# A change to a kernel

A Trainium2 kernel in raw Bass. Each change is traced through the code before it is run; then its result is given, and at the end why.

## The inputs

From the reference program:

~~~python
kernel_name = 'mk_perceiver_d1_seqx_r4_a92f51'
~~~

The reference program's inputs, by name, type and shape:

~~~text
x: float32 [8, 64, 256]
ctx_1024: float32 [8, 256, 256]
mask_BxS2_ik0: int32 [8, 256]
L0_xattn_q_w: float32 [256, 256]
L0_xattn_q_b: float32 [256]
L0_xattn_k_w: float32 [256, 256]
L0_xattn_k_b: float32 [256]
L0_xattn_v_w: float32 [256, 256]
L0_xattn_v_b: float32 [256]
L0_attn_Uq: float32 [8, 32, 32]
L0_attn_Vq: float32 [8, 32, 32]
L0_attn_bq: float32 [8, 32]
L0_attn_Uk: float32 [8, 32, 32]
L0_attn_Vk: float32 [8, 32, 32]
L0_attn_bk: float32 [8, 32]
L0_attn_Uv: float32 [8, 32, 32]
L0_attn_Vv: float32 [8, 32, 32]
L0_attn_bv: float32 [8, 32]
L0_ffn_rw1: float32 [256, 1024]
L0_ffn_rb1: float32 [1024]
L0_ffn_rw2: float32 [1024, 8]
L0_ffn_rb2: float32 [8]
L0_ffn_w1: float32 [8, 256, 1024]
L0_ffn_b1: float32 [8, 1024]
L0_ffn_w2: float32 [8, 1024, 256]
L0_ffn_b2: float32 [8, 256]
~~~

## The kernel

This version passes the check below. Parts that the changes do not touch are left out, as marked.

~~~python
from contextlib import ExitStack
import concourse.bass as bass
from concourse import mybir
F32 = mybir.dt.float32
F16 = mybir.dt.float16
BF16 = mybir.dt.bfloat16
I32 = mybir.dt.int32
U32 = mybir.dt.uint32
ALU = mybir.AluOpType
ACT = mybir.ActivationFunctionType
AX = mybir.AxisListType
P = 128
EPS = 1e-5
MASKED = -1e30
def perceiver_layer(nc, x, ctx_in, mask, q_w, q_b, k_w, k_b, v_w, v_b, Uq, Vq, bq, Uk, Vk, bk, Uv, Vv, bv,
                    rw1, rb1, rw2, rb2, w1, b1, w2, b2, out):
    B, SQ, D = x.shape
    SK = ctx_in.shape[1]
    XH = 16
    XD = D // XH
    H, DH, R = Uq.shape
    E, _, HID = w1.shape
    DC = D // P
    NT = B * SQ // P
    KT = B * SK // P
    HC = HID // P
    NTOK = B * SQ
    NU = B * DC
    PAIRS = P // XD // 2
    NBLK = 15
    WSCALE = 64.0
    NCHUNK = 1 + 2 * E
    STAGE = 3
    XSCALE = XD ** -0.5
    SSCALE = DH ** -0.5
    VW = XD + 1
    es = ExitStack()
    with es:
        def sb(name, shape, dt=F32):
            return es.enter_context(nc.sbuf_tensor(name, shape, dt))
        def sem(name):
            return es.enter_context(nc.semaphore(name))
# ... lines 43 to 52 left out
        before = sb("before", [P, P], F16)
        ones16 = sb("ones16", [P, P], F16)
        headmask = sb("headmask", [P, P // XD])
        blockmask = sb("blockmask", [P, P // DH])
        iota_f = sb("iota_f", [P, NBLK])
        slot_ids = sb("slot_ids", [P, NBLK * P], F16)
        ones_row = sb("ones_row", [1, P], BF16)
        NB = 4 * DC + HC + E * HC
# ... lines 61 to 63 left out
        b2_sb = sb("b2_sb", [E, D])
        stage = sb("stage", [P, STAGE, DC * HID])
        rw2_sb = sb("rw2_sb", [P, HC, E])
        rw2p = sb("rw2p", [P, 2, HC, E], F16)
# ... lines 68 to 73 left out
        gap = sb("gap", [P, NT])
        th = sb("th", [P, NT])
        p1 = sb("p1", [P, NT])
        p2 = sb("p2", [P, NT])
        pick = sb("pick", [P, 2, NT, E])
        picked = sb("picked", [P, NT, E], F16)
        we1 = sb("we1", [P, NT, E])
        we2 = sb("we2", [P, NT, E])
        we = sb("we", [P, NT, E])
        wep = sb("wep", [P, NT, E, 2], F16)
        weT = sb("weT", [E, NT, P])
        count = sb("count", [P, E])
        nblk = sb("nblk", [P, 3, E])
        nincl = sb("nincl", [P, E])
        first = sb("first", [P, E])
        gslot = sb("gslot", [P, NT, E])
        slot12 = sb("slot12", [P, 2, NT, E])
        slot = sb("slot", [P, 2, NT])
        owner3 = sb("owner3", [1, NBLK, E])
        owner_f = sb("owner_f", [1, NBLK])
        owner = sb("owner", [1, NBLK], I32)
        onehot = sb("onehot", [P, 3, NT, P], F16)
        onehotT = sb("onehotT", [P, 4, NTOK], F16)
        xg = sb("xg", [P, 2, 2, DC, P], F16)
        h32 = sb("h32", [P, 2, 4 * P])
        hp = sb("hp", [P, 2, 2, HC, P], F16)
        rw1p = hp[:, :, :, :, :].rearrange("p a l c n -> p (a l c n)").rearrange("p (l c n) -> p l c n", l=2, c=DC)
        wslot = sb("wslot", [P, NBLK])
        y32 = sb("y32", [P, 2, D])
        yp = sb("yp", [P, 2, 2, D], F16)
        attn = es.enter_context(ExitStack())
        def asb(name, shape, dt=F32):
            return attn.enter_context(nc.sbuf_tensor(name, shape, dt))
        ctx_ring = asb("ctx_ring", [P, 8, NTOK])
        ctx_sb = ctx_ring[:, 0:4].rearrange("p a n -> p (a n)").rearrange("p (g k d) -> p g k d", g=2, d=D)
        ctxT = ctx_ring[:, 4:8].rearrange("p (c g) n -> p c g n", g=2)
        wT = asb("wT", [P, 3, DC, D])
        wraw = asb("wraw", [P, 3, DC, D])
        uvbd = wraw[:, :, :, :].rearrange("p i c d -> p (i c d)").rearrange("p (i c d) -> p i c d", i=6, d=P)
        uT = asb("uT", [P, 3, DC, P])
        uv = asb("uv", [P, 6, DC, R])
# ... lines 115 to 128 left out
        prob = asb("prob", [P, 2, PAIRS, SK])
        mask_i = prob[0:1].rearrange("p u g k -> p (u g k)").bitcast(I32)
        pT_hi = asb("pT_hi", [P, 2, 2, PAIRS, P], F16)
        pT_lo = asb("pT_lo", [P, 2, 2, PAIRS, P], F16)
# ... lines 133 to 148 left out
        ps = es.enter_context(nc.psum_tensor("ps", [P, 8, 512], F32))
# ... lines 150 to 213 left out
        x3t_done = sem("x3t_done")
        x3t_hi_out = sem("x3t_hi_out")
        x3t_lo_out = sem("x3t_lo_out")
        x3p_ready = sem("x3p_ready")
        split_hi = sem("split_hi")
        split_lo = sem("split_lo")
        rw2_ready = sem("rw2_ready")
        r1_done = sem("r1_done")
        r1_act = sem("r1_act")
        r1_hi = sem("r1_hi")
        r1_lo = sem("r1_lo")
        lg_done = sem("lg_done")
        gap_ready = sem("gap_ready")
        th_ready = sem("th_ready")
        picked_ready = sem("picked_ready")
        rank_done = sem("rank_done")
        owner_ready = sem("owner_ready")
        we_ready = sem("we_ready")
        wet_done = sem("wet_done")
        wet_out = sem("wet_out")
        onehot_ready = sem("onehot_ready")
        xg_done = sem("xg_done")
        xg_out = sem("xg_out")
        turn_done = sem("turn_done")
        turn_out = sem("turn_out")
        h_done = sem("h_done")
        h_act = sem("h_act")
        h_hi = sem("h_hi")
        h_lo = sem("h_lo")
        y_done = sem("y_done")
        y_act = sem("y_act")
        y_pair = sem("y_pair")
        sum_done = sem("sum_done")
        out_ready = sem("out_ready")
        stored = sem("stored")
        block = es.enter_context(nc.Block())
        QB, KB, SQB, SKB, RB, EB = 0, DC, 2 * DC, 3 * DC, 4 * DC, 4 * DC + HC
        CONSTS = 17
        @block.sync
        def _(sp):
            sp.dma_start(xs[:, :, :], x.rearrange("(t b) s d -> (b s) t d", b=2)).then_inc(in_x, 16)
            for i, w in enumerate((q_w, k_w, v_w)):
                sp.dma_start(wraw[:, i], w.rearrange("(c p) d -> p c d", p=P)).then_inc(in_w[i], 16)
            rows = [(q_b, 0), (k_b, DC)]
            for a, r in rows:
                sp.dma_start(brow[r:r + DC, :], a.rearrange("(c p) -> c p", p=P)).then_inc(in_brow, 16)
            for a, r in ((bq, SQB), (bk, SKB)):
                sp.dma_start(brow[r:r + DC, :], a.rearrange("(c h) d -> c (h d)", c=DC)).then_inc(in_brow, 16)
            sp.dma_start(brow[RB:RB + HC, :], rb1.rearrange("(c p) -> c p", p=P)).then_inc(in_brow, 16)
            sp.dma_start(brow[EB:EB + E * HC, :], b1.rearrange("e (c p) -> (e c) p", p=P)).then_inc(in_brow, 16)
            sp.dma_start(mask_i[:, :], mask.rearrange("b k -> (b k)").unsqueeze(0)).then_inc(in_mask, 16)
            ctx_g = ctx_in.rearrange("b (k p) d -> p (b k) d", p=P)
            for n in range(2):
                sp.dma_start(ctx_sb[:, n], ctx_g[:, 4 * n:4 * n + 4]).then_inc(in_ctx[n], 16)
            for i, a in enumerate((Vq, Vk, Vv, Uq, Uk, Uv)):
                sp.dma_start(uv[:, i], a.rearrange("(c h) r d -> (h r) c d", c=DC)).then_inc(in_uv, 16)
            sp.dma_start(vb_all[:, :], v_b.partition_broadcast(P)).then_inc(in_vb, 16)
            sp.dma_start(bv_all[:, :], bv.rearrange("h d -> (h d)").partition_broadcast(P)).then_inc(in_misc, 16)
            sp.dma_start(rb2_all[:, :], rb2.partition_broadcast(P)).then_inc(in_misc, 16)
            sp.dma_start(b2_sb[:, :], b2).then_inc(in_misc, 16)
            sp.dma_start(rw2_sb[:, :, :], rw2.rearrange("(c p) e -> p c e", p=P)).then_inc(in_rw2, 16)
            for n in range(2, 4):
                sp.wait_ge(ct_done, 2 * (n - 1))
                sp.dma_start(ctx_sb[:, n % 2], ctx_g[:, 4 * n:4 * n + 4]).then_inc(in_ctx[n], 16)
            for k in range(NCHUNK):
                if k >= STAGE:
                    sp.wait_ge(split_lo, k - STAGE + 1)
                if k == 0:
                    src = rw1.rearrange("(c p) h -> p c h", p=P)
                else:
                    src = (w1, w2)[(k - 1) % 2][(k - 1) // 2].rearrange("(c p) h -> p c h", p=P)
                sp.dma_start(stage[:, k % STAGE, :].rearrange("p (c h) -> p c h", c=src.shape[1]),
                             src).then_inc(in_stage[k % STAGE], 16)
            out_v = out.rearrange("(t b) s d -> (b s) t d", b=2)
            for t in range(NT):
                sp.wait_ge(out_ready, t + 1)
                sp.dma_start(out_v[:, t], xn[:, t]).then_inc(stored, 16)
            sp.wait_ge(stored, 16 * NT)
        @block.gpsimd
        def _(pool):
            step = [0]
            def link(ins):
                step[0] += 1
                ins.then_inc(consts, 1)
                pool.wait_ge(consts, step[0])
            def norm_scale(n, t):
                pool.wait_ge(var_ready, n * NT + t + 1)
                pool.tensor_tensor(rstd[:, n, t:t + 1], vareps[:, n, t:t + 1], minus_half[:, t:t + 1],
                                   ALU.pow).then_inc(rstd_ready, 1)
            link(pool.memset(ident[:, :], 0.0))
            link(pool.affine_select(out=ident[:, :], in_=ident[:, :], compare_op=ALU.not_equal, fill=1.0,
                                    base=0, pattern=[[-1, P]], channel_multiplier=1))
            link(pool.memset(minus_half[:, :], -0.5))
            for t in range(NT):
                norm_scale(0, t)
            link(pool.memset(ones_row[:, :], 1.0))
            for m, width in ((headmask, XD), (blockmask, DH)):
                n = P // width
                link(pool.memset(m[:, :], 1.0))
                link(pool.affine_select(out=m[:, :], in_=m[:, :], compare_op=ALU.is_ge, fill=0.0,
                                        base=0, pattern=[[-width, n]], channel_multiplier=1))
                link(pool.affine_select(out=m[:, :], in_=m[:, :], compare_op=ALU.is_ge, fill=0.0,
                                        base=width - 1, pattern=[[width, n]], channel_multiplier=-1))
            link(pool.memset(v_hi[:, :, :, XD:VW], 1.0))
            link(pool.memset(v_lo[:, :, :, XD:VW], 0.0))
            link(pool.tensor_copy(ident16[:, :], ident[:, :]))
            link(pool.memset(ones16[:, :], 1.0))
            link(pool.affine_select(out=before[:, :], in_=ones16[:, :], compare_op=ALU.is_gt, fill=0.0,
                                    base=0, pattern=[[1, P]], channel_multiplier=-1))
            link(pool.iota(iota_f[:, :], pattern=[[1, NBLK]], base=0, channel_multiplier=0,
                           allow_small_or_imprecise_dtypes=True))
            link(pool.iota(slot_ids[:, :], pattern=[[1, NBLK * P]], base=0, channel_multiplier=0,
                           allow_small_or_imprecise_dtypes=True))
            assert step[0] == CONSTS
            pool.wait_ge(in_uv, 96)
            pool.wait_ge(wt_done, 3)
            for i in range(6):
                pool.tensor_tensor(uvbd[:, i].rearrange("p c (h r) -> p c h r", r=R),
                                   uv[:, i].unsqueeze(2).broadcast_to([P, DC, P // DH, R]),
                                   blockmask[:, :].unsqueeze(1).unsqueeze(3).broadcast_to([P, DC, P // DH, R]),
                                   ALU.mult).then_inc(bd_ready, 1)
            for n in (1, 2):
                for t in range(NT):
                    norm_scale(n, t)
            for t in range(NT):
                pool.wait_ge(xn_ready, 2 * NT + t + 1)
                pool.tensor_copy(x3p[:, 0, t, :], xn[:, t, :]).then_inc(x3p_ready, 1)
                pool.wait_ge(x3p_ready, 2 * t + 1)
                pool.tensor_tensor(x3p[:, 1, t, :], xn[:, t, :], x3p[:, 0, t, :], ALU.subtract).then_inc(x3p_ready, 1)
        @block.tensor
        def _(pe):
# ... lines 345 to 354 left out
            def turn_tiles(t, bank, done):
                for j in range(2):
                    pe.wait_ge(xn_ready, done[1] + t + j + 1)
                    for dc in range(DC):
                        m = pe.transpose(ps[:, bank, (dc * 2 + j) * P:(dc * 2 + j + 1) * P],
                                         xn[:, t + j, dc * P:(dc + 1) * P], ident[:, :])
                m.then_inc(done[0], 1)
# ... lines 362 to 370 left out
            def turn_context(n):
                pe.wait_ge(in_ctx[n], 16)
                if n:
                    pe.wait_ge(ct_out_d, n)
                    pe.wait_ge(ct_out_a, n)
                for j in range(2):
                    for i in range(2):
                        for dc in range(DC):
                            m = pe.transpose(ps[:, j, (dc * 2 + i) * P:(dc * 2 + i + 1) * P],
                                             ctx_sb[:, n % 2, 2 * j + i, dc * P:(dc + 1) * P], ident[:, :])
                    m.then_inc(ct_done, 1)
# ... lines 382 to 417 left out
            def scores(u):
# ... lines 419 to 425 left out
                if u >= 2:
                    pe.wait_ge(exp_ready, u - 1)
                for half in range(2):
                    bank = 2 * (u % 2) + half
                    pe.matmul(ps[:, bank, :], ones_row[:, :],
                              mask_row[:, b * SK:(b + 1) * SK].unsqueeze(1).broadcast_to([1, 2, SK]),
                              start=True, stop=False, skip_group_check=True)
                    for i in range(2):
                        pair = 2 * half + i
                        dst = ps[:, bank, i * SK:(i + 1) * SK]
                        lh = qbd_hi[:, c, b, 2 * pair:2 * pair + 2, :]
                        ll = qbd_lo[:, c, b, 2 * pair:2 * pair + 2, :]
                        keys = slice(b * SK, (b + 1) * SK)
                        pe.matmul(dst, ll, kT_hi[:, c, keys], start=False, stop=False, skip_group_check=True)
                        pe.matmul(dst, lh, kT_lo[:, c, keys], start=False, stop=False, skip_group_check=True)
                        m = pe.matmul(dst, lh, kT_hi[:, c, keys], start=False, stop=(i == 1),
                                      skip_group_check=True)
                m.then_inc(sc_done, 1)
            def turn_probs(u):
                pe.wait_ge(exp_ready, u + 1)
                for kt in range(2):
                    if u:
                        pe.wait_ge(pt_lo_out, 2 * (u - 1) + kt + 1)
                    else:
                        pe.wait_ge(v_lo_out, 8)
                    for pair in range(PAIRS):
                        m = pe.transpose(ps[:, 4 + kt, pair * P:(pair + 1) * P],
                                         prob[:, u % 2, pair, kt * P:(kt + 1) * P], ident[:, :])
                    m.then_inc(pt_done, 1)
            def times_values(u):
                b, c = divmod(u, DC)
                if u == 0:
                    pe.wait_ge(m_out, 1)
                if c == 0 and b >= 2:
                    pe.wait_ge(on_ready, b - 1)
                pe.wait_ge(pt_lo_out, 2 * u + 2)
# ... lines 462 to 482 left out
            def shift(t):
                for j in range(2):
                    b = 2 * t + j
                    pe.wait_ge(on_ready, b + 1)
                    for h2 in range(2):
                        dst = ps[64 * j:64 * j + 64, t, 0:D].rearrange(
                            "q (o h d) -> q o h d", h=2, d=XD)[:, :, h2, :]
                        m = pe.matmul(dst, ident[:, 64 * h2:64 * h2 + 64], on[:, b, :, :], start=True, stop=True)
                m.then_inc(sh_done, 1)
# ... lines 492 to 513 left out
            for t in range(NT):
                for k in range(8):
# ... lines 516 to 521 left out
                    kl = s_kl[:, c, b * SQ:(b + 1) * SQ]
                    pe.matmul(dst, ll, kh, start=True, stop=False)
                    pe.matmul(dst, lh, kl, start=False, stop=False)
                    m = pe.matmul(dst, lh, kh, start=False, stop=True)
                m.then_inc(ssc_done, 1)
            pe.wait_ge(sv_lo_out, 2)
            for t in range(NT):
# ... lines 529 to 540 left out
                for k in range(8):
# ... lines 542 to 545 left out
                    ph, pl = s_pTh[rows, t, k // 2, :], s_pTl[rows, t, k // 2, :]
                    pe.matmul(dst, pl, s_vh[rows, t, feats], start=True, stop=False)
                    pe.matmul(dst, ph, s_vl[rows, t, feats], start=False, stop=False)
                    m = pe.matmul(dst, ph, s_vh[rows, t, feats], start=False, stop=True)
                m.then_inc(spv_done, 1)
            for t in range(NT):
# ... lines 552 to 583 left out
                                      start=(n == 0), stop=(n == 3 * HC - 1))
                        n += 1
            m.then_inc(lg_done, 1)
            pe.wait_ge(picked_ready, 1)
            for t in range(NT):
                for k in range(t + 1):
                    pe.matmul(ps[:, 5, t * E:(t + 1) * E], (before if k == t else ones16)[:, :], picked[:, k, :],
                              start=(k == 0), stop=(k == t))
            for t in range(NT):
                m = pe.matmul(ps[:, 6, 0:E], ones16[:, :], picked[:, t, :], start=(t == 0), stop=(t == NT - 1))
            m.then_inc(rank_done, 1)
            pe.wait_ge(we_ready, 2)
            for t in range(NT):
                m = pe.transpose(ps[0:E, 7, t * P:(t + 1) * P], we[:, t, :], ident[:, :])
            m.then_inc(wet_done, 1)
            pe.wait_ge(wet_out, 1)
            for t in range(NT):
                pe.matmul(ps[:, t // 2, (t % 2) * D:(t % 2 + 1) * D], weT[:, t, :], b2_sb[:, :],
                          start=(t % 2 == 0), stop=False, skip_group_check=True)
            pe.wait_ge(owner_ready, 1)
            expert = [pe.value_load(owner[0:1, b:b + 1], min_val=0, max_val=E - 1) for b in range(NBLK)]
            turned = ps[:, 6, :].bitcast(F16)
            def gather(b):
                pe.wait_ge(onehot_ready, b + 1)
                if b:
                    pe.wait_ge(xg_out, b)
                    pe.wait_ge(turn_out, b)
                else:
                    pe.wait_ge(x3p_ready, 2 * NT)
                for l in range(2):
                    for dc in range(DC):
                        for t in range(NT):
                            m = pe.matmul(ps[:, 5, (l * DC + dc) * P:(l * DC + dc + 1) * P],
                                          x3p[:, l, t, dc * P:(dc + 1) * P], onehot[:, b % 3, t, :],
                                          start=(t == 0), stop=(t == NT - 1))
                m.then_inc(xg_done, 1)
                for t in range(NT):
                    pe.transpose(turned[:, t * P:(t + 1) * P], onehot[:, b % 3, t, :], ident16[:, :])
                for t in range(NT):
                    m = pe.matmul(ps[:, 6, 2 * P:2 * P + 2],
                                  onehot[:, b % 3, t, :], wep[:, t, bass.ds(expert[b], 1), :].rearrange("p e l -> p (e l)"),
                                  start=(t == 0), stop=(t == NT - 1))
                m.then_inc(turn_done, 1)
            def hidden(b):
                pe.wait_ge(xg_out, b + 1)
                pe.wait_ge(split_hi, 2 * min(b, E - 1) + 2)
                pe.wait_ge(split_lo, 2 * min(b, E - 1) + 2)
                for half in range(2):
                    if b:
                        pe.wait_ge(h_act, 2 * (b - 1) + half + 1)
                    for i in range(4):
                        hc = 4 * half + i
                        n = 0
                        for dc in range(DC):
                            for wl, xl in ((1, 0), (0, 1), (0, 0)):
                                w = wp[:, bass.ds(expert[b], 1), wl, dc * HID + hc * P:dc * HID + (hc + 1) * P]
                                m = pe.matmul(ps[:, 2 + half, i * P:(i + 1) * P], w.rearrange("p e n -> p (e n)"),
                                              xg[:, b % 2, xl, dc, :], start=(n == 0), stop=(n == 5))
                                n += 1
                    m.then_inc(h_done, 1)
            def output(b):
                pe.wait_ge(split_hi, 2 * min(b, E - 1) + 3)
                pe.wait_ge(split_lo, 2 * min(b, E - 1) + 3)
                if b:
                    pe.wait_ge(y_act, b)
                n = 0
                for hc in range(HC):
                    if hc % 4 == 0:
                        pe.wait_ge(h_lo, 2 * b + hc // 4 + 1)
                    for hl, wl in ((1, 0), (0, 1), (0, 0)):
                        w = wp[:, bass.ds(expert[b], 1), 2 + wl, hc * D:(hc + 1) * D]
                        m = pe.matmul(ps[:, 4, 0:D], hp[:, b % 2, hl, hc, :], w.rearrange("p e n -> p (e n)"),
                                      start=(n == 0), stop=(n == 3 * HC - 1))
                        n += 1
                m.then_inc(y_done, 1)
            def combine(b):
                pe.wait_ge(y_pair, b + 1)
                for t in range(NT):
                    for l in (1, 0):
                        m = pe.matmul(ps[:, t // 2, (t % 2) * D:(t % 2 + 1) * D], onehotT[:, b % 4, t * P:(t + 1) * P],
                                      yp[:, b % 2, l, :], start=False, stop=(b == NBLK - 1 and l == 0),
                                      skip_group_check=True)
                m.then_inc(sum_done, 1)
            gather(0)
            gather(1)
            hidden(0)
            for b in range(NBLK):
                if b + 2 < NBLK:
                    gather(b + 2)
                if b + 1 < NBLK:
                    hidden(b + 1)
                output(b)
                if b:
                    combine(b - 1)
            combine(NBLK - 1)
        @block.scalar
        def _(act):
            for i in range(2):
                act.wait_ge(xt_done, i + 1)
                act.copy(xnT[:, :, 2 * i * P:(2 * i + 2) * P], ps[:, 4 + i, :].rearrange("p (c n) -> p c n", c=DC)).then_inc(xt_out, 1)
            def split(k):
                act.wait_ge(in_stage[k % STAGE], 16 * (k // STAGE + 1))
                dst = rw1p[:, 0].rearrange("p c n -> p (c n)") if k == 0 else wp[:, (k - 1) // 2, 2 * ((k - 1) % 2), :]
                act.mul(dst, stage[:, k % STAGE, :], WSCALE).then_inc(split_hi, 1)
            def turned_context(n):
                act.wait_ge(ct_done, 2 * n + 2)
                if n >= 2:
                    act.wait_ge(v_done, 2 * (n - 1))
                act.copy(ctxT[:, :, n % 2, 2 * P:4 * P], ps[:, 1, :].rearrange("p (c n) -> p c n", c=DC)).then_inc(ct_out_a, 1)
            turned_context(0)
            for n in range(4):
                if n + 1 < 4:
                    turned_context(n + 1)
                for oc in range(DC):
                    act.wait_ge(k_done, DC * n + oc + 1)
# ... lines 699 to 709 left out
            def exps(u):
                act.wait_ge(max_ready, u + 1)
                if u >= 2:
                    act.wait_ge(pt_done, 2 * (u - 1))
                for pair in range(PAIRS):
                    m = act.activation(prob[:, u % 2, pair, :],
                                       ps[:, 2 * (u % 2) + pair // 2, (pair % 2) * SK:(pair % 2 + 1) * SK],
                                       ACT.Exp, bias=nmax[:, u, pair:pair + 1])
                m.then_inc(exp_ready, 1)
# ... lines 719 to 743 left out
                act.activation(s_sc[:, t], s_sc[:, t], ACT.Exp).then_inc(sexp_ready, 1)
            for t in range(NT):
                act.wait_ge(spt_done, t + 1)
                act.copy(s_pTh[:, t], ps[:, t % 2, :].rearrange("p (g q) -> p g q", g=4)).then_inc(spt_hi_out, 1)
            for i in range(2):
                act.wait_ge(x3t_done, i + 1)
                act.copy(x3T[:, 0, :, 2 * i * P:(2 * i + 2) * P],
                         ps[:, i, :].rearrange("p (c n) -> p c n", c=DC)).then_inc(x3t_hi_out, 1)
            for hc in range(HC):
                act.wait_ge(r1_done, hc + 1)
                if hc >= 2:
                    act.wait_ge(r1_lo, hc - 1)
                act.activation(h32[:, hc % 2, :], ps[:, 2 + hc % 2, :], ACT.Silu,
                               bias=biasT[:, RB + hc:RB + hc + 1], scale=1 / WSCALE).then_inc(r1_act, 1)
                if hc in (1, 3, 5):
                    split(5 + hc // 2)
            act.wait_ge(gap_ready, 1)
            act.activation(th[:, :], gap[:, :], ACT.Tanh, scale=0.5).then_inc(th_ready, 1)
            split(8)
            act.wait_ge(owner_ready, 1)
            expert = [act.value_load(owner[0:1, b:b + 1], min_val=0, max_val=E - 1) for b in range(NBLK)]
            def gathered(b):
                act.wait_ge(xg_done, b + 1)
                if b >= 2:
                    act.wait_ge(h_done, 2 * (b - 1))
                act.copy(xg[:, b % 2], ps[:, 5, :].rearrange("p (l c n) -> p l c n", l=2, c=DC)).then_inc(xg_out, 1)
            def hidden(b):
                for half in range(2):
                    act.wait_ge(h_done, 2 * b + half + 1)
                    if b:
                        act.wait_ge(h_lo, 2 * (b - 1) + half + 1)
                    for i in range(4):
                        bias = biasT[:, EB:EB + E * HC].rearrange("p (e c) -> p e c", c=HC)[
                            :, bass.ds(expert[b], 1), 4 * half + i]
                        m = act.activation(h32[:, half, i * P:(i + 1) * P], ps[:, 2 + half, i * P:(i + 1) * P],
                                           ACT.Silu, bias=bias, scale=1 / WSCALE)
                    m.then_inc(h_act, 1)
            def output(b):
                act.wait_ge(y_done, b + 1)
                act.wait_ge(turn_out, b + 1)
                if b >= 2:
                    act.wait_ge(y_pair, b - 1)
                act.mul(y32[:, b % 2, :], ps[:, 4, 0:D], wslot[:, b:b + 1]).then_inc(y_act, 1)
            gathered(0)
            gathered(1)
            hidden(0)
            for b in range(NBLK):
                if b + 2 < NBLK:
                    gathered(b + 2)
                if b + 1 < NBLK:
                    hidden(b + 1)
                output(b)
                if b < 4:
                    split(9 + 2 * b)
                    split(10 + 2 * b)
        @block.vector
        def _(dve):
            step = [0]
            def link(ins):
                step[0] += 1
                ins.then_inc(dve_step, 1)
                dve.wait_ge(dve_step, step[0])
            def norm_stats(n, t):
                link(dve.bn_stats(stats[:, n, t, :], xs[:, t, :]))
                link(dve.bn_aggr(mv[:, n, t, :], stats[:, n, t, :]))
                dve.tensor_scalar(vareps[:, n, t:t + 1], mv[:, n, t, 1:2], EPS, None, ALU.add).then_inc(var_ready, 1)
            def norm_apply(n, t):
                dve.wait_ge(rstd_ready, n * NT + t + 1)
                dve.tensor_scalar(xn[:, t, :], xs[:, t, :], mv[:, n, t, 0:1], rstd[:, n, t:t + 1],
                                  ALU.subtract, ALU.mult).then_inc(xn_ready, 1)
            dve.wait_ge(in_x, 16)
            for t in range(NT):
# ... lines 816 to 826 left out
            for oc in range(DC):
                dve.wait_ge(q_done, oc + 1)
                link(dve.tensor_scalar(q32[:, oc, :], ps[:, 6 + oc, :], biasT[:, QB + oc:QB + oc + 1], XSCALE,
                                       ALU.add, ALU.mult))
                link(dve.tensor_copy(qh[:, oc, :], q32[:, oc, :]))
                dve.tensor_tensor(ql[:, oc, :], q32[:, oc, :], qh[:, oc, :], ALU.subtract).then_inc(q_out, 1)
            dve.wait_ge(q_out, DC)
            dve.wait_ge(consts, 7)
            def spread_queries(oc, heads):
                for h in heads:
                    for src, dst in ((qh, qbd_hi), (ql, qbd_lo)):
                        m = dve.tensor_scalar(dst[:, oc, :, h, :], src[:, oc, :].rearrange("p (b q) -> p b q", b=B),
                                              headmask[:, h:h + 1], None, ALU.mult)
                return m
            def split(k):
                dve.wait_ge(split_hi, k + 1)
                if k == 0:
                    hi, lo = (rw1p[:, l].rearrange("p c n -> p (c n)") for l in range(2))
                else:
                    hi, lo = (wp[:, (k - 1) // 2, 2 * ((k - 1) % 2) + l, :] for l in range(2))
                dve.scalar_tensor_tensor(out=lo, in0=stage[:, k % STAGE, :], scalar=WSCALE, in1=hi,
                                         op0=ALU.mult, op1=ALU.subtract).then_inc(split_lo, 1)
            def turned_context(n):
                dve.wait_ge(ct_done, 2 * n + 1)
                if n >= 2:
                    dve.wait_ge(v_done, 2 * (n - 1))
                dve.tensor_copy(ctxT[:, :, n % 2, 0:2 * P], ps[:, 0, :].rearrange("p (c n) -> p c n", c=DC)).then_inc(ct_out_d, 1)
            turned_context(0)
            for n in range(4):
                if n + 1 < 4:
                    turned_context(n + 1)
                for oc in range(DC):
                    dve.wait_ge(k_hi_out, DC * n + oc + 1)
                    dve.scalar_tensor_tensor(out=kT_lo[:, oc, n * 512:(n + 1) * 512], in0=ps[:, 2 + oc, :],
                                             scalar=biasT[:, KB + oc:KB + oc + 1],
                                             in1=kT_hi[:, oc, n * 512:(n + 1) * 512],
                                             op0=ALU.add, op1=ALU.subtract).then_inc(k_lo_out, 1)
                for j in range(2):
                    dve.wait_ge(v_hi_out, 2 * n + j + 1)
                    t = 4 * n + 2 * j
                    dve.tensor_tensor(v_lo[:, t:t + 2, :, 0:XD],
                                      ps[:, 4 + j, :].rearrange("p (t h d) -> p t h d", t=2, d=XD),
                                      v_hi[:, t:t + 2, :, 0:XD], ALU.subtract).then_inc(v_lo_out, 1)
                half = range(4 * (n % 2), 4 * (n % 2) + 4)
                m = spread_queries(n // 2, half)
                if n % 2:
                    m.then_inc(qbd_ready, 1)
# ... lines 874 to 880 left out
            for t in range(NT):
                m = dve.tensor_tensor(xs[:, t, :], xs[:, t, :], vb_all[:, :], ALU.add)
            link(m)
            def maxima(u):
                dve.wait_ge(sc_done, u + 1)
                dve.tensor_reduce(nmax[:, u, :],
                                  ps[:, 2 * (u % 2):2 * (u % 2) + 2, :].rearrange("p a (i k) -> p (a i) k", i=2),
                                  AX.X, ALU.max, negate=True).then_inc(max_ready, 1)
            def normalise(b):
                dve.wait_ge(pv_done, DC * (b + 1))
                o = ps[:, 6 + b % 2, 0:DC * PAIRS * 2 * VW].rearrange("p (o h d) -> p o h d", h=2, d=VW)
                for h2 in range(2):
                    r = slice(64 * h2, 64 * h2 + 64)
                    m = dve.reciprocal(orec[r, b, :], o[r, :, h2, XD])
                link(m)
                for h2 in range(2):
                    r = slice(64 * h2, 64 * h2 + 64)
                    m = dve.tensor_tensor(on[r, b], o[r, :, h2, 0:XD],
                                          orec[r, b, :].unsqueeze(2).broadcast_to([64, DC * PAIRS, XD]), ALU.mult)
                m.then_inc(on_ready, 1)
            split(0)
            dve.wait_ge(in_rw2, 16)
            dve.tensor_scalar(rw2p[:, 0], rw2_sb[:, :, :], WSCALE, None, ALU.mult).then_inc(rw2_ready, 1)
            dve.wait_ge(rw2_ready, 1)
            dve.scalar_tensor_tensor(out=rw2p[:, 1], in0=rw2_sb[:, :, :], scalar=WSCALE, in1=rw2p[:, 0],
# ... lines 906 to 908 left out
            for u in range(NU):
                if u + 2 < NU:
                    maxima(u + 2)
                for kt in range(2):
                    dve.wait_ge(pt_hi_out, 2 * u + kt + 1)
                    dve.tensor_tensor(pT_lo[:, u % 2, kt], ps[:, 4 + kt, :].rearrange("p (g q) -> p g q", g=PAIRS),
                                      pT_hi[:, u % 2, kt], ALU.subtract).then_inc(pt_lo_out, 1)
                if u >= DC and u % DC == 0:
                    normalise(u // DC - 1)
                if u in (4, 6, 8, 10):
                    split(u // 2 - 1)
            normalise(B - 1)
            for t in range(NT):
                dve.wait_ge(sh_done, t + 1)
                m = dve.tensor_tensor(xs[:, t, :], ps[:, t, 0:D], xs[:, t, :], ALU.add)
                m.then_inc(x1_ready, 1)
                dve.wait_ge(x1_ready, t + 1)
# ... lines 926 to 929 left out
            for t in range(NT):
                m = dve.tensor_tensor(xs[:, t, :], xs[:, t, :], bv_all[:, :], ALU.add)
            link(m)
            dve.wait_ge(sq_done, 1)
            for oc in range(DC):
                link(dve.tensor_scalar(s_q32[:, oc, :], ps[:, 6 + oc, :], biasT[:, SQB + oc:SQB + oc + 1], SSCALE,
                                       ALU.add, ALU.mult))
            link(dve.tensor_copy(s_qh[:, :, :], s_q32[:, :, :]))
            link(dve.tensor_tensor(s_ql[:, :, :], s_q32[:, :, :], s_qh[:, :, :], ALU.subtract))
            for oc in range(DC):
                for h in range(P // DH):
                    for src, dst in ((s_qh, s_qbd_hi), (s_ql, s_qbd_lo)):
                        m = dve.tensor_scalar(dst[:, oc, :, h, :], src[:, oc, :].rearrange("p (b q) -> p b q", b=B),
                                              blockmask[:, h:h + 1], None, ALU.mult)
            m.then_inc(sqbd_ready, 1)
            dve.wait_ge(sk_hi_out, 1)
            for oc in range(DC):
                m = dve.scalar_tensor_tensor(out=s_kl[:, oc, :], in0=ps[:, 2 + oc, :],
                                             scalar=biasT[:, SKB + oc:SKB + oc + 1], in1=s_kh[:, oc, :],
                                             op0=ALU.add, op1=ALU.subtract)
            m.then_inc(sk_lo_out, 1)
            for i in range(2):
# ... lines 952 to 954 left out
            for t in range(NT):
                dve.wait_ge(ssc_done, t + 1)
                s = ps[:, 4 + t, :].rearrange("p (k q) -> p k q", k=8)
                link(dve.tensor_reduce(s_max[:, t, :], s, AX.X, ALU.max))
                dve.tensor_tensor(s_sc[:, t], s, s_max[:, t, :].unsqueeze(2).broadcast_to([P, 8, SQ]),
                                  ALU.subtract).then_inc(ssub_ready, 1)
            for t in range(NT):
                dve.wait_ge(sexp_ready, t + 1)
                link(dve.tensor_reduce(s_sum[:, t, :], s_sc[:, t], AX.X, ALU.add))
                link(dve.reciprocal(s_rec[:, t, :], s_sum[:, t, :]))
            for t in range(NT):
# ... lines 966 to 977 left out
            for t in range(NT):
                dve.wait_ge(ssh_done, t + 1)
                dve.tensor_tensor(xs[:, t, :], ps[:, 6 + t % 2, 0:D], xs[:, t, :], ALU.add).then_inc(x2_ready, 1)
                dve.wait_ge(x2_ready, t + 1)
                norm_stats(2, t)
# ... lines 983 to 997 left out
            link(dve.scalar_tensor_tensor(out=logit[:, :, :], in0=ps[:, 4, 0:NT * E].rearrange("p (t e) -> p t e", t=NT),
                                          scalar=1 / WSCALE, in1=rb2_all[:, :].unsqueeze(1).broadcast_to([P, NT, E]),
                                          op0=ALU.mult, op1=ALU.add))
            for t in range(NT):
                m = dve.max(top[:, t, :], logit[:, t, :])
# ... lines 1003 to 1012 left out
            link(m)
            dve.tensor_tensor(picked[:, :, :], pick[:, 0], pick[:, 1], ALU.add).then_inc(picked_ready, 1)
            dve.wait_ge(th_ready, 1)
            dve.tensor_scalar(p1[:, :], th[:, :], 0.5, 0.5, ALU.mult, ALU.add)
            link(dve.tensor_scalar(p2[:, :], th[:, :], -0.5, 0.5, ALU.mult, ALU.add))
            dve.tensor_tensor(we1[:, :, :], pick[:, 0], p1[:, :].unsqueeze(2).broadcast_to([P, NT, E]), ALU.mult)
            link(dve.tensor_tensor(we2[:, :, :], pick[:, 1], p2[:, :].unsqueeze(2).broadcast_to([P, NT, E]), ALU.mult))
            link(dve.tensor_tensor(we[:, :, :], we1[:, :, :], we2[:, :, :], ALU.add))
            dve.tensor_copy(wep[:, :, :, 0], we[:, :, :]).then_inc(we_ready, 1)
            dve.wait_ge(we_ready, 1)
            dve.tensor_tensor(wep[:, :, :, 1], we[:, :, :], wep[:, :, :, 0], ALU.subtract).then_inc(we_ready, 1)
            dve.wait_ge(rank_done, 1)
            link(dve.tensor_copy(count[:, :], ps[:, 6, 0:E]))
            link(dve.tensor_scalar(nblk[:, 0, :], count[:, :], float(P), 1.0, ALU.is_gt, ALU.add))
            link(dve.scalar_tensor_tensor(out=nblk[:, 1, :], in0=count[:, :], scalar=2.0 * P, in1=nblk[:, 0, :],
                                          op0=ALU.is_gt, op1=ALU.add))
            link(dve.scalar_tensor_tensor(out=nblk[:, 2, :], in0=count[:, :], scalar=3.0 * P, in1=nblk[:, 1, :],
                                          op0=ALU.is_gt, op1=ALU.add))
            link(dve.tensor_tensor_scan(nincl[:, :], ones16[:, 0:E], nblk[:, 2, :], 0.0, ALU.mult, ALU.add))
            link(dve.tensor_tensor(first[:, :], nincl[:, :], nblk[:, 2, :], ALU.subtract))
            link(dve.tensor_tensor(owner3[:, :, :], first[0:1, :].unsqueeze(1).broadcast_to([1, NBLK, E]),
                                   iota_f[0:1, :].unsqueeze(2).broadcast_to([1, NBLK, E]), ALU.is_le))
            link(dve.tensor_reduce(owner_f[:, :], owner3[:, :, :], AX.X, ALU.add))
            dve.tensor_scalar(owner[:, :], owner_f[:, :], -1.0, None, ALU.add).then_inc(owner_ready, 1)
            for t in range(NT):
                m = dve.scalar_tensor_tensor(out=gslot[:, t, :], in0=first[:, :], scalar=float(P),
                                             in1=ps[:, 5, t * E:(t + 1) * E], op0=ALU.mult, op1=ALU.add)
            link(m)
            for k in range(2):
                m = dve.tensor_tensor(slot12[:, k], pick[:, k], gslot[:, :, :], ALU.mult)
            link(m)
            link(dve.tensor_reduce(slot[:, :, :], slot12[:, :, :, :], AX.X, ALU.add))
            def one_hot(b):
                if b >= 3:
                    dve.wait_ge(turn_done, b - 2)
                for t in range(NT):
                    m = dve.tensor_scalar(onehot[:, b % 3, t, :], slot_ids[:, b * P:(b + 1) * P],
                                          slot[:, 0, t:t + 1], None, ALU.is_equal)
                link(m)
                for t in range(NT):
                    m = dve.scalar_tensor_tensor(out=onehot[:, b % 3, t, :], in0=slot_ids[:, b * P:(b + 1) * P],
                                                 scalar=slot[:, 1, t:t + 1], in1=onehot[:, b % 3, t, :],
                                                 op0=ALU.is_equal, op1=ALU.add)
                m.then_inc(onehot_ready, 1)
            def turned(b):
                dve.wait_ge(turn_done, b + 1)
                if b >= 4:
                    dve.wait_ge(sum_done, b - 3)
                dve.tensor_copy(onehotT[:, b % 4, :], ps[:, 6, 0:2 * P].bitcast(F16))
                link(dve.tensor_reduce(wslot[:, b:b + 1], ps[:, 6, 2 * P:2 * P + 2], AX.X, ALU.add))
                dve.tensor_scalar(wslot[:, b:b + 1], wslot[:, b:b + 1], 1 / WSCALE, None, ALU.mult).then_inc(turn_out, 1)
            def hidden(b):
                for half in range(2):
                    dve.wait_ge(h_act, 2 * b + half + 1)
                    if b >= 2:
                        dve.wait_ge(y_done, b - 1)
                    src = h32[:, half, :].rearrange("p (c n) -> p c n", c=4)
                    dve.tensor_copy(hp[:, b % 2, 0, 4 * half:4 * half + 4, :], src).then_inc(h_hi, 1)
                    dve.wait_ge(h_hi, 2 * b + half + 1)
                    dve.tensor_tensor(hp[:, b % 2, 1, 4 * half:4 * half + 4, :], src,
                                      hp[:, b % 2, 0, 4 * half:4 * half + 4, :], ALU.subtract).then_inc(h_lo, 1)
            def output(b):
                dve.wait_ge(y_act, b + 1)
                if b >= 2:
                    dve.wait_ge(sum_done, b - 1)
                link(dve.tensor_copy(yp[:, b % 2, 0, :], y32[:, b % 2, :]))
                dve.tensor_tensor(yp[:, b % 2, 1, :], y32[:, b % 2, :], yp[:, b % 2, 0, :], ALU.subtract).then_inc(y_pair, 1)
            one_hot(0)
            dve.wait_ge(wet_done, 1)
            dve.tensor_copy(weT[:, :, :], ps[0:E, 7, :].rearrange("e (t n) -> e t n", t=NT)).then_inc(wet_out, 1)
            one_hot(1)
            one_hot(2)
            split(6)
            turned(0)
            turned(1)
            split(7)
            split(8)
            hidden(0)
            for b in range(NBLK):
                if b + 3 < NBLK:
                    one_hot(b + 3)
                if b + 2 < NBLK:
                    turned(b + 2)
                if b + 1 < NBLK:
                    hidden(b + 1)
                output(b)
                if b < 4:
                    split(9 + 2 * b)
                    split(10 + 2 * b)
            dve.wait_ge(sum_done, NBLK)
            for t in range(NT):
                dve.tensor_tensor(xn[:, t, :], ps[:, t // 2, (t % 2) * D:(t % 2 + 1) * D], xs[:, t, :],
                                  ALU.add).then_inc(out_ready, 1)
_INS = ["x", "ctx_1024", "mask_BxS2_ik0", "L0_xattn_q_w", "L0_xattn_q_b", "L0_xattn_k_w", "L0_xattn_k_b",
        "L0_xattn_v_w", "L0_xattn_v_b", "L0_attn_Uq", "L0_attn_Vq", "L0_attn_bq", "L0_attn_Uk", "L0_attn_Vk",
        "L0_attn_bk", "L0_attn_Uv", "L0_attn_Vv", "L0_attn_bv", "L0_ffn_rw1", "L0_ffn_rb1", "L0_ffn_rw2",
        "L0_ffn_rb2", "L0_ffn_w1", "L0_ffn_b1", "L0_ffn_w2", "L0_ffn_b2"]
_OUT = ((8, 64, 256), "float32")
def kernel(**inputs):
    import numpy as _np
    import concourse.bacc as _bacc
    from concourse import mybir as _mybir
    from concourse.bass_utils import run_bass_kernel_spmd as _run
    nc = _bacc.Bacc("TRN2", target_bir_lowering=False, num_devices=1)
    arrays, args = {}, []
    for name in _INS:
        a = _np.ascontiguousarray(inputs[name])
        arrays[f"in_{name}_dram"] = a
        args.append(nc.dram_tensor(f"in_{name}_dram", a.shape, _mybir.dt.from_np(a.dtype), kind="ExternalInput").ap())
    args.append(nc.dram_tensor("out_0_dram", _OUT[0], _mybir.dt.from_np(_np.dtype(_OUT[1])), kind="ExternalOutput").ap())
# ... lines 1123 to 1126 left out
~~~

## The check

Each version is built for the chip and then run in the instruction-level simulator with its race detector on. The run must end, and the outputs must be finite and agree with the reference within bounds. A version can fail by a data race, a semaphore race, a deadlock, NaN or inf, wrong values, a read of memory that it has not written, or a refusal by the build. The simulator fills memory that was never written with NaN and refuses most reads of bytes that still belong to an earlier tile.

## Change 1, to the kernel above

~~~diff
--- before.py
+++ after.py
@@ -91,7 +91,7 @@
         slot = sb("slot", [P, 2, NT])
         owner3 = sb("owner3", [1, NBLK, E])
         owner_f = sb("owner_f", [1, NBLK])
-        owner = sb("owner", [1, NBLK], I32)
+        owner = sb("owner", [1, NBLK + 1], I32)
         onehot = sb("onehot", [P, 3, NT, P], F16)
         onehotT = sb("onehotT", [P, 4, NTOK], F16)
         xg = sb("xg", [P, 2, 2, DC, P], F16)
@@ -231,10 +231,12 @@
         we_ready = sem("we_ready")
         wet_done = sem("wet_done")
         wet_out = sem("wet_out")
+        first_choice = sem("first_choice")
         onehot_ready = sem("onehot_ready")
         xg_done = sem("xg_done")
         xg_out = sem("xg_out")
         turn_done = sem("turn_done")
+        wslot_sum = sem("wslot_sum")
         turn_out = sem("turn_out")
         h_done = sem("h_done")
         h_act = sem("h_act")
@@ -242,8 +244,10 @@
         h_lo = sem("h_lo")
         y_done = sem("y_done")
         y_act = sem("y_act")
+        y_hi = sem("y_hi")
         y_pair = sem("y_pair")
         sum_done = sem("sum_done")
+        all_summed = sem("all_summed")
         out_ready = sem("out_ready")
         stored = sem("stored")
         block = es.enter_context(nc.Block())
@@ -601,7 +605,17 @@
                 pe.matmul(ps[:, t // 2, (t % 2) * D:(t % 2 + 1) * D], weT[:, t, :], b2_sb[:, :],
                           start=(t % 2 == 0), stop=False, skip_group_check=True)
             pe.wait_ge(owner_ready, 1)
-            expert = [pe.value_load(owner[0:1, b:b + 1], min_val=0, max_val=E - 1) for b in range(NBLK)]
+            blocks = pe.value_load(owner[0:1, NBLK:NBLK + 1], min_val=E, max_val=NBLK)
+            expert = {}
+            def if_used(stage, b):
+                if E <= b < NBLK:
+                    with pe.If(blocks > b):
+                        stage(b)
+                elif 0 <= b < E:
+                    stage(b)
+            def load_expert(b):
+                if b < NBLK:
+                    expert[b] = pe.value_load(owner[0:1, b:b + 1], min_val=0, max_val=E - 1)
             turned = ps[:, 6, :].bitcast(F16)
             def gather(b):
                 pe.wait_ge(onehot_ready, b + 1)
@@ -661,21 +675,22 @@
                 for t in range(NT):
                     for l in (1, 0):
                         m = pe.matmul(ps[:, t // 2, (t % 2) * D:(t % 2 + 1) * D], onehotT[:, b % 4, t * P:(t + 1) * P],
-                                      yp[:, b % 2, l, :], start=False, stop=(b == NBLK - 1 and l == 0),
+                                      yp[:, b % 2, l, :], start=False, stop=False,
                                       skip_group_check=True)
                 m.then_inc(sum_done, 1)
+            load_expert(0)
+            load_expert(1)
             gather(0)
             gather(1)
             hidden(0)
             for b in range(NBLK):
-                if b + 2 < NBLK:
-                    gather(b + 2)
-                if b + 1 < NBLK:
-                    hidden(b + 1)
-                output(b)
-                if b:
-                    combine(b - 1)
-            combine(NBLK - 1)
+                load_expert(b + 2)
+                if_used(gather, b + 2)
+                if_used(hidden, b + 1)
+                if_used(output, b)
+                if_used(combine, b - 1)
+            if_used(combine, NBLK - 1)
+            pe.drain().then_inc(all_summed, 1)
         @block.scalar
         def _(act):
             for i in range(2):
@@ -761,20 +776,21 @@
             act.activation(th[:, :], gap[:, :], ACT.Tanh, scale=0.5).then_inc(th_ready, 1)
             split(8)
             act.wait_ge(owner_ready, 1)
-            expert = [act.value_load(owner[0:1, b:b + 1], min_val=0, max_val=E - 1) for b in range(NBLK)]
+            blocks = act.value_load(owner[0:1, NBLK:NBLK + 1], min_val=E, max_val=NBLK)
             def gathered(b):
                 act.wait_ge(xg_done, b + 1)
                 if b >= 2:
                     act.wait_ge(h_done, 2 * (b - 1))
                 act.copy(xg[:, b % 2], ps[:, 5, :].rearrange("p (l c n) -> p l c n", l=2, c=DC)).then_inc(xg_out, 1)
             def hidden(b):
+                expert = act.value_load(owner[0:1, b:b + 1], min_val=0, max_val=E - 1)
                 for half in range(2):
                     act.wait_ge(h_done, 2 * b + half + 1)
                     if b:
                         act.wait_ge(h_lo, 2 * (b - 1) + half + 1)
                     for i in range(4):
                         bias = biasT[:, EB:EB + E * HC].rearrange("p (e c) -> p e c", c=HC)[
-                            :, bass.ds(expert[b], 1), 4 * half + i]
+                            :, bass.ds(expert, 1), 4 * half + i]
                         m = act.activation(h32[:, half, i * P:(i + 1) * P], ps[:, 2 + half, i * P:(i + 1) * P],
                                            ACT.Silu, bias=bias, scale=1 / WSCALE)
                     m.then_inc(h_act, 1)
@@ -784,15 +800,19 @@
                 if b >= 2:
                     act.wait_ge(y_pair, b - 1)
                 act.mul(y32[:, b % 2, :], ps[:, 4, 0:D], wslot[:, b:b + 1]).then_inc(y_act, 1)
+            def if_used(stage, b):
+                if E <= b < NBLK:
+                    with act.If(blocks > b):
+                        stage(b)
+                elif b < E:
+                    stage(b)
             gathered(0)
             gathered(1)
             hidden(0)
             for b in range(NBLK):
-                if b + 2 < NBLK:
-                    gathered(b + 2)
-                if b + 1 < NBLK:
-                    hidden(b + 1)
-                output(b)
+                if_used(gathered, b + 2)
+                if_used(hidden, b + 1)
+                if_used(output, b)
                 if b < 4:
                     split(9 + 2 * b)
                     split(10 + 2 * b)
@@ -1033,7 +1053,8 @@
             link(dve.tensor_tensor(owner3[:, :, :], first[0:1, :].unsqueeze(1).broadcast_to([1, NBLK, E]),
                                    iota_f[0:1, :].unsqueeze(2).broadcast_to([1, NBLK, E]), ALU.is_le))
             link(dve.tensor_reduce(owner_f[:, :], owner3[:, :, :], AX.X, ALU.add))
-            dve.tensor_scalar(owner[:, :], owner_f[:, :], -1.0, None, ALU.add).then_inc(owner_ready, 1)
+            dve.tensor_copy(owner[:, NBLK:], nincl[0:1, E - 1:E])
+            dve.tensor_scalar(owner[:, 0:NBLK], owner_f[:, :], -1.0, None, ALU.add).then_inc(owner_ready, 1)
             for t in range(NT):
                 m = dve.scalar_tensor_tensor(out=gslot[:, t, :], in0=first[:, :], scalar=float(P),
                                              in1=ps[:, 5, t * E:(t + 1) * E], op0=ALU.mult, op1=ALU.add)
@@ -1048,7 +1069,8 @@
                 for t in range(NT):
                     m = dve.tensor_scalar(onehot[:, b % 3, t, :], slot_ids[:, b * P:(b + 1) * P],
                                           slot[:, 0, t:t + 1], None, ALU.is_equal)
-                link(m)
+                m.then_inc(first_choice, 1)
+                dve.wait_ge(first_choice, b + 1)
                 for t in range(NT):
                     m = dve.scalar_tensor_tensor(out=onehot[:, b % 3, t, :], in0=slot_ids[:, b * P:(b + 1) * P],
                                                  scalar=slot[:, 1, t:t + 1], in1=onehot[:, b % 3, t, :],
@@ -1059,7 +1081,8 @@
                 if b >= 4:
                     dve.wait_ge(sum_done, b - 3)
                 dve.tensor_copy(onehotT[:, b % 4, :], ps[:, 6, 0:2 * P].bitcast(F16))
-                link(dve.tensor_reduce(wslot[:, b:b + 1], ps[:, 6, 2 * P:2 * P + 2], AX.X, ALU.add))
+                dve.tensor_reduce(wslot[:, b:b + 1], ps[:, 6, 2 * P:2 * P + 2], AX.X, ALU.add).then_inc(wslot_sum, 1)
+                dve.wait_ge(wslot_sum, b + 1)
                 dve.tensor_scalar(wslot[:, b:b + 1], wslot[:, b:b + 1], 1 / WSCALE, None, ALU.mult).then_inc(turn_out, 1)
             def hidden(b):
                 for half in range(2):
@@ -1075,8 +1098,15 @@
                 dve.wait_ge(y_act, b + 1)
                 if b >= 2:
                     dve.wait_ge(sum_done, b - 1)
-                link(dve.tensor_copy(yp[:, b % 2, 0, :], y32[:, b % 2, :]))
+                dve.tensor_copy(yp[:, b % 2, 0, :], y32[:, b % 2, :]).then_inc(y_hi, 1)
+                dve.wait_ge(y_hi, b + 1)
                 dve.tensor_tensor(yp[:, b % 2, 1, :], y32[:, b % 2, :], yp[:, b % 2, 0, :], ALU.subtract).then_inc(y_pair, 1)
+            def if_used(stage, b):
+                if E <= b < NBLK:
+                    with dve.If(blocks > b):
+                        stage(b)
+                elif b < E:
+                    stage(b)
             one_hot(0)
             dve.wait_ge(wet_done, 1)
             dve.tensor_copy(weT[:, :, :], ps[0:E, 7, :].rearrange("e (t n) -> e t n", t=NT)).then_inc(wet_out, 1)
@@ -1088,18 +1118,17 @@
             split(7)
             split(8)
             hidden(0)
+            dve.wait_ge(owner_ready, 1)
+            blocks = dve.value_load(owner[0:1, NBLK:NBLK + 1], min_val=E, max_val=NBLK)
             for b in range(NBLK):
-                if b + 3 < NBLK:
-                    one_hot(b + 3)
-                if b + 2 < NBLK:
-                    turned(b + 2)
-                if b + 1 < NBLK:
-                    hidden(b + 1)
-                output(b)
+                if_used(one_hot, b + 3)
+                if_used(turned, b + 2)
+                if_used(hidden, b + 1)
+                if_used(output, b)
                 if b < 4:
                     split(9 + 2 * b)
                     split(10 + 2 * b)
-            dve.wait_ge(sum_done, NBLK)
+            dve.wait_ge(all_summed, 1)
             for t in range(NT):
                 dve.tensor_tensor(xn[:, t, :], ps[:, t // 2, (t % 2) * D:(t % 2 + 1) * D], xs[:, t, :],
                                   ALU.add).then_inc(out_ready, 1)
~~~

### Trace

1. Hunks in diff order.
- `owner` grows from 15 to 16 int32 on one partition.
- New semaphores: `first_choice`, `wslot_sum`, `y_hi`, `all_summed`.
- PE: `blocks` is loaded from `owner[0, 15]`, and `if_used` and `load_expert` are added; `expert` becomes a dict.
- PE `combine`: `stop` is now always False, on banks 0 and 1.
- PE loop: stages run through `if_used`, then `pe.drain().then_inc(all_summed, 1)`.
- ACT: `blocks` is loaded, `expert` is loaded inside `hidden`, and the loop is guarded.
- DVE: a `tensor_copy` into `owner[:, NBLK:]`; the `tensor_scalar` writes `owner[:, 0:NBLK]`.
- DVE `one_hot`, `turned`, `output`: three `link` calls become dedicated semaphores.
- DVE loop is guarded; the last wait becomes `all_summed >= 1`.

2. Who writes `owner[0, 15]`? `dve.tensor_copy(owner[:, NBLK:], nincl[0:1, E - 1:E])`, shape [1,1] to [1,1], fp32 to int32 in SBUF, a legal cast on DVE. Its source `nincl` was written by a linked scan. The copy carries no increment; `owner_ready` is on the following `tensor_scalar`. The two write disjoint bytes, 60..63 and 0..59. The Trainium skill's VectorE page says the next op does not start until the pipe empties, and its PSUM page calls the VectorE queue strict FIFO. It also warns that a same-engine read after write needs a semaphore, but the reader here is a register load after `wait_ge(owner_ready, 1)`, set by the later op. All three engines wait on it: PE and ACT before their loads, DVE by `dve.wait_ge(owner_ready, 1)`. Ordered.

3. Is the value within `min_val=E, max_val=NBLK`? Per expert, `nblk[2]` is 1 plus (count>128) plus (count>256) plus (count>384). NTOK is 512, so a count never exceeds 512 and 4 is enough. With 1024 picks and NBLK = 15, the constants fit E = 8: minimum 8, every expert having at least one block. An expert's excess over count/128 is below 1 when its count is positive and exactly 1 when it is empty. If k experts are empty, the total is at most k + 8 + (8-k-1) = 15. The range holds.

4. Do skipped blocks carry data? `gslot` is `first * 128 + rank`, so every slot lies below 128 * `blocks`. For b >= `blocks` the one-hot is all zero and its `combine` would have added zeros. Skipping changes nothing in the sum.

5. Do the guards agree across engines? Take `blocks` = 10. PE runs gather, hidden, output and combine for b = 0..9. ACT runs gathered, hidden and output for 0..9, and DVE runs one_hot, turned, hidden and output for 0..9. b < 8 is unconditional everywhere. Prologues touch b = 0, 1, 2 only. PE guards `combine(-1)` by `0 <= b < E`. ACT and DVE never pass a negative b. For b+2 = 15, 16 or b+3 = 17 neither branch fires. When `blocks` = 15 the final `if_used(combine, 14)` runs.

6. Could a used stage wait for a skipped increment? `one_hot(b)` needs `turn_done >= b-2`, from gather(b-3). `turned(b)` needs `sum_done >= b-3`, from combine(b-4). `gather(b)` needs `xg_out >= b` and `turn_out >= b`, from b-1. `hidden(b)` on PE needs `h_act >= 2(b-1)+half+1`, and DVE `output(b)` needs `sum_done >= b-1`, from combine(b-2). Every threshold names a lower or the same block, so at b = 9 all are met by used blocks. Issue order inside an iteration is the old one: at b = 5 DVE `turned(7)` needs `sum_done >= 4`, set by combine(3), which PE issues in iteration 4. PE reached it after output(4), which needs nothing from DVE's iteration 5. No cycle.

7. Would counters skew when a block is skipped? `dve_step` would, since `step[0]` advances at build time. The three `link` calls in guarded stages are gone: `first_choice` b+1, `wslot_sum` b+1, `y_hi` b+1. DVE `hidden` uses `h_hi` 2b+half+1 and has no link. At b = 0 the values are 1, 1, 1; at b = 14 they are 15, with one increment per used block in order. No link follows the loop. Each semaphore is incremented only by DVE and waited on immediately, so no other increment can meet the wait.

8. Do the unconditional splits still match? `split(9 + 2 * b)` and `split(10 + 2 * b)` stay for b < 4 on ACT and DVE, k = 9..16. PE needs at most `2 * 7 + 3` = 17, reached at k = 16. SP waits only for `split_lo`. Closed.

9. Is each `expert[b]` loaded before use? `load_expert(0)` and `(1)` precede the prologue; iteration b loads b+2 before gather(b+2), outside the If. Unused entries of `owner` hold E-1 because every `first` <= b, so the bound holds there too. The register exists when hidden(b+2) and output(b+2) use it in other Ifs, and those share the condition `blocks > b+2`. ACT loads its own inside `hidden`, next to the use.

10. Does permanent `stop=False` harm the final read of banks 0 and 1? The Trainium skill's PSUM page says `last_mm` has no observable effect on the chip. These matmuls carry `skip_group_check=True`. In `scores`, the i = 0 half of a bank ends with `stop=False` and is then read by `maxima`, though a stop does follow on the other half. A small doubt about the builder remains; values do not depend on it.

11. Does `all_summed` order the last combine before DVE reads? Combines carry `sum_done` at a count that varies, so the wait moved to the drain. The Trainium skill's PSUM page says a drain waits for the engine to go fully idle and is the place for a standalone increment. It is outside every If, so it fires exactly once, after combine(`blocks`-1). The overwrite of `xn` stays safe: PE waited for `x3p_ready >= 2 * NT` in gather(0), before the drain. `y32`, `yp` and `onehotT` have no later writer.

12. Neighbours: the DVE value load sits after `hidden(0)` and its wait is already satisfied. Ring reuse of `onehot` (3), `onehotT` (4), `yp` and `xg` (2) keeps its waits unchanged. Space growth is 4 bytes; four more semaphores join the roughly one hundred lines of declarations.

13. Weighing: no fault found. The riskiest new access is the DVE read of banks 0 and 1 after a data-dependent last combine, closed by `pe.drain().then_inc(all_summed, 1)`. Residual doubt lies in register and branch handling by the build. The forecast is a pass.

Verdict before the run: it passes the check (chance of passing: 84 in 100).

### Result

The version passed the check.

## Why change 1 passed

A near version deadlocked:

~~~text
DeadlockException: Deadlock detected!
simulate(): machine quiescent with 6 timeline(s) still parked — deadlock:
  Core 0: DVE waits for an instruction of its own.
  The program has branches, so an instruction said to be still to come may never run.
  Core 0: DVE is stuck at I-10990 (TensorScalarPtr, kernel.py:1081): dve_step (Sem122) is 106 and must be >= 107. DVE I-11011 (TensorCopy, kernel.py:1096) would add 1, but comes 12 instructions after this wait, on the same engine; 10 more instructions would add to it.
[cut]
~~~

From that version to this one:

~~~diff
--- before.py
+++ after.py
@@ -232,8 +232,10 @@
         wet_done = sem("wet_done")
         wet_out = sem("wet_out")
+        first_choice = sem("first_choice")
         onehot_ready = sem("onehot_ready")
         xg_done = sem("xg_done")
         xg_out = sem("xg_out")
         turn_done = sem("turn_done")
+        wslot_sum = sem("wslot_sum")
         turn_out = sem("turn_out")
         h_done = sem("h_done")
@@ -243,4 +245,5 @@
         y_done = sem("y_done")
         y_act = sem("y_act")
+        y_hi = sem("y_hi")
         y_pair = sem("y_pair")
         sum_done = sem("sum_done")
@@ -1067,5 +1070,6 @@
                     m = dve.tensor_scalar(onehot[:, b % 3, t, :], slot_ids[:, b * P:(b + 1) * P],
                                           slot[:, 0, t:t + 1], None, ALU.is_equal)
-                link(m)
+                m.then_inc(first_choice, 1)
+                dve.wait_ge(first_choice, b + 1)
                 for t in range(NT):
                     m = dve.scalar_tensor_tensor(out=onehot[:, b % 3, t, :], in0=slot_ids[:, b * P:(b + 1) * P],
@@ -1078,5 +1082,6 @@
                     dve.wait_ge(sum_done, b - 3)
                 dve.tensor_copy(onehotT[:, b % 4, :], ps[:, 6, 0:2 * P].bitcast(F16))
-                link(dve.tensor_reduce(wslot[:, b:b + 1], ps[:, 6, 2 * P:2 * P + 2], AX.X, ALU.add))
+                dve.tensor_reduce(wslot[:, b:b + 1], ps[:, 6, 2 * P:2 * P + 2], AX.X, ALU.add).then_inc(wslot_sum, 1)
+                dve.wait_ge(wslot_sum, b + 1)
                 dve.tensor_scalar(wslot[:, b:b + 1], wslot[:, b:b + 1], 1 / WSCALE, None, ALU.mult).then_inc(turn_out, 1)
             def hidden(b):
@@ -1094,5 +1099,6 @@
                 if b >= 2:
                     dve.wait_ge(sum_done, b - 1)
-                link(dve.tensor_copy(yp[:, b % 2, 0, :], y32[:, b % 2, :]))
+                dve.tensor_copy(yp[:, b % 2, 0, :], y32[:, b % 2, :]).then_inc(y_hi, 1)
+                dve.wait_ge(y_hi, b + 1)
                 dve.tensor_tensor(yp[:, b % 2, 1, :], y32[:, b % 2, :], yp[:, b % 2, 0, :], ALU.subtract).then_inc(y_pair, 1)
             def if_used(stage, b):
~~~

The weakest place is a build-time count beside a run-time branch. `link` raises `step[0]` while the program is built, but under `dve.If(blocks > b)` its `then_inc` may never run. Every later wait on `dve_step` would then ask for too much.

The near version kept `link` in `one_hot`, `turned` and `output`. Its message shows DVE at a TensorScalarPtr with `dve_step` at 106, needing 107. This is likely the `wslot` scale after the linked reduce in `turned`. In the first iteration whose `if_used(one_hot, b + 3)` is skipped, `turned(b + 2)` still runs, exactly one increment short. The next increment the message names, a TensorCopy 12 instructions later, fits the linked copy in `output`, on the same stuck engine.

This version counts by block: `dve.wait_ge(first_choice, b + 1)`, `dve.wait_ge(wslot_sum, b + 1)` and `dve.wait_ge(y_hi, b + 1)`. Used blocks are the prefix 0 to `blocks` - 1, so the threshold for block b needs only blocks up to b. In the kernel before the change `link` was safe because no stage was skipped. The end is protected likewise: `pe.drain().then_inc(all_summed, 1)` stands outside every `If`, where `sum_done` at `NBLK` might never come. The rule follows from the code, and the message confirms it.

The trace in hindsight. Step 7 decided it, naming `dve_step` as the counter that would skew; steps 6 and 11 closed the cross-engine waits and the final read.

Step 8 is false in "SP waits only for `split_lo`": SP also waits for `ct_done`, `out_ready` and `stored`; `split_lo` is its only wait for reusing `stage`.

Step 2 is false in "the next op does not start until the pipe empties": the skill's VectorE page adds that a next op that is not held starts earlier. The simulator accepted `owner_ready` as covering the copy before it; that proves nothing about the chip.

Step 12's semaphore total rests partly on left-out declarations. The run settles step 10's builder doubt and the register and branch doubt of step 13.

To carry over. When stages of an unrolled loop are put under run-time branches, check that every semaphore threshold used in or after them counts only increments that certainly run, such as a per-block count over a used prefix, and not a running count kept at build time.
